# Tidying of semaphore names and waits, and a re-spacing of the cross-attention query projections and softmax sums across the pair loop

A Trainium2 kernel in raw Bass, reviewed for correctness before it was run.

## The reference

~~~python
import numpy as np
import jax
import jax.numpy as jnp
def _softmax(x, axis=-1):
    return jax.nn.softmax(x, axis=axis)
def _gelu(x):
    return jax.nn.gelu(x, approximate=True)
def _silu(x):
    return jax.nn.silu(x)
def _sigmoid(x):
    return jax.nn.sigmoid(x)
def _layernorm(x, axis=-1, eps=1e-05):
    m = jnp.mean(x, axis=axis, keepdims=True)
    v = jnp.var(x, axis=axis, keepdims=True)
    return (x - m) / jnp.sqrt(v + eps)
def _scatter_add(tgt, idx, src, axis=0):
    return tgt.at[idx].add(src)
def _segment_sum(src, seg, n):
    return jax.ops.segment_sum(src, seg, n)
kernel_name = 'mk_decoder_postln_d1_seqx_r8_17ec0c'
def setup_inputs(seed: int=0):
    np.random.seed(seed)
    _w = jnp.asarray
    def _rec_inputs():
        import jax
        import jax.numpy as jnp
        _rk = jax.random.key(seed)
        x = 7.22e-05 + 1 * jax.random.normal(jax.random.fold_in(_rk, 1), (16, 56, 256), jnp.float32)
        _lenS = 56 - jax.random.randint(jax.random.fold_in(_rk, 7), (16,), 0, max(1, 56 // 4) + 1, jnp.int32)
        _lenS2 = 1500 - jax.random.randint(jax.random.fold_in(_rk, 8), (16,), 0, max(1, 1500 // 4) + 1, jnp.int32)
        _ctx_512P = jax.random.normal(jax.random.fold_in(_rk, 11), (16, 16, 64), jnp.float32)
        _ctx_512c = jax.random.dirichlet(jax.random.fold_in(_rk, 511), 0.3 * jnp.ones((16,), jnp.float32), (16, 1500))
        _ctx_512t = jnp.einsum('bsk,bkd->bsd', _ctx_512c, _ctx_512P)
        _ctx_512t = _ctx_512t * jax.lax.rsqrt(jnp.mean(jnp.square(_ctx_512t)) + 1e-12) * 0.953939
        ctx_512 = -0.000514642 + 1.00011 * (_ctx_512t + 0.3 * jax.random.normal(jax.random.fold_in(_rk, 611), (16, 1500, 64), jnp.float32))
        return (x, ctx_512)
    x, ctx_512 = _rec_inputs()
    def _L0_attn_setup():
        import jax, jax.numpy as jnp
        import numpy as np
        import math
        D_MODEL = 256
        N_HEADS = 16
        D_HEAD = 128
        BATCH = 2
        SEQ = 256
        key = jax.random.key(seed)
        ks = jax.random.split(key, 5)
        std = 0.02
        x = jax.random.normal(ks[0], (BATCH, SEQ, D_MODEL), dtype=jnp.float32)
        W_Q = std * jax.random.normal(ks[1], (N_HEADS, D_HEAD, D_MODEL), dtype=jnp.float32)
        W_K = std * jax.random.normal(ks[2], (N_HEADS, D_HEAD, D_MODEL), dtype=jnp.float32)
        W_V = std * jax.random.normal(ks[3], (N_HEADS, D_HEAD, D_MODEL), dtype=jnp.float32)
        W_O = std * jax.random.normal(ks[4], (N_HEADS, D_MODEL, D_HEAD), dtype=jnp.float32)
        return {'x': x, 'W_Q': W_Q, 'W_K': W_K, 'W_V': W_V, 'W_O': W_O}
    _L0_attn_all = _L0_attn_setup()
    _L0_attn_in = {k: v for k, v in _L0_attn_all.items() if k in ('W_Q', 'W_K', 'W_V', 'W_O')}
    del _L0_attn_all
    def _L0_xattn_setup():
        import jax, jax.numpy as jnp
        import numpy as np
        B, S, H, NH, L = (2, 256, 256, 16, 64)
        HD = H // NH
        key = jax.random.key(seed)
        k1, k2, k3, k4, k5 = jax.random.split(key, 5)
        scale = 0.02
        return {'q': jax.random.normal(k1, (B, S, H), dtype=jnp.float32), 'latent_kv': jax.random.normal(k2, (B, S, L), dtype=jnp.float32), 'Wq': jax.random.normal(k3, (H, H), dtype=jnp.float32) * scale, 'Wkv_expand': jax.random.normal(k4, (2 * H, L), dtype=jnp.float32) * scale, 'Wout': jax.random.normal(k5, (H, H), dtype=jnp.float32) * scale}
    _L0_xattn_all = _L0_xattn_setup()
    _L0_xattn_in = {k: v for k, v in _L0_xattn_all.items() if k in ('Wq', 'Wkv_expand', 'Wout')}
    del _L0_xattn_all
    def _L0_ffn_setup():
        import jax, jax.numpy as jnp
        import numpy as np
        B, S, D, K, R = (4, 256, 256, 8, 64)
        key = jax.random.key(seed)
        ks = jax.random.split(key, 7)
        x = jax.random.normal(ks[0], (B, S, D), dtype=jnp.float32)
        U = jax.random.normal(ks[1], (K, D, R), dtype=jnp.float32) * 0.02
        V = jax.random.normal(ks[2], (K, R, D), dtype=jnp.float32) * 0.02
        W1 = jax.random.normal(ks[3], (D, D), dtype=jnp.float32) * 0.02
        b1 = jnp.zeros((D,), dtype=jnp.float32)
        W2 = jax.random.normal(ks[4], (D, K), dtype=jnp.float32) * 0.02
        b2 = jnp.zeros((K,), dtype=jnp.float32)
        return {'x': x, 'U': U, 'V': V, 'W1': W1, 'b1': b1, 'W2': W2, 'b2': b2}
    _L0_ffn_all = _L0_ffn_setup()
    _L0_ffn_in = {k: v for k, v in _L0_ffn_all.items() if k in ('U', 'V', 'W1', 'b1', 'W2', 'b2')}
    del _L0_ffn_all
    return {'x': x, 'ctx_512': ctx_512, 'L0_attn_W_Q': _L0_attn_in['W_Q'], 'L0_attn_W_K': _L0_attn_in['W_K'], 'L0_attn_W_V': _L0_attn_in['W_V'], 'L0_attn_W_O': _L0_attn_in['W_O'], 'L0_xattn_Wq': _L0_xattn_in['Wq'], 'L0_xattn_Wkv_expand': _L0_xattn_in['Wkv_expand'], 'L0_xattn_Wout': _L0_xattn_in['Wout'], 'L0_ffn_U': _L0_ffn_in['U'], 'L0_ffn_V': _L0_ffn_in['V'], 'L0_ffn_W1': _L0_ffn_in['W1'], 'L0_ffn_b1': _L0_ffn_in['b1'], 'L0_ffn_W2': _L0_ffn_in['W2'], 'L0_ffn_b2': _L0_ffn_in['b2']}
def reference(x, ctx_512, L0_attn_W_Q, L0_attn_W_K, L0_attn_W_V, L0_attn_W_O, L0_xattn_Wq, L0_xattn_Wkv_expand, L0_xattn_Wout, L0_ffn_U, L0_ffn_V, L0_ffn_W1, L0_ffn_b1, L0_ffn_W2, L0_ffn_b2):
    import jax
    import jax.numpy as jnp
    def _L0_attn_ref(x, W_Q, W_K, W_V, W_O):
        import jax, jax.numpy as jnp
        import numpy as np
        import math
        D_MODEL = 256
        N_HEADS = 16
        D_HEAD = 128
        BATCH = 2
        SEQ = 256
        d_head = W_Q.shape[1]
        seq_len = x.shape[1]
        scale = 1.0 / math.sqrt(d_head)
        q = jnp.einsum('bsd,hed->bhse', x, W_Q)
        k = jnp.einsum('bsd,hed->bhse', x, W_K)
        v = jnp.einsum('bsd,hed->bhse', x, W_V)
        scores = jnp.einsum('bhse,bhme->bhsm', q, k) * scale
        causal = jnp.triu(jnp.ones((seq_len, seq_len), dtype=bool), k=1)
        scores = jnp.where(causal, jnp.float32(-1000000000.0), scores)
        pattern = jax.nn.softmax(scores, axis=-1)
        z = jnp.einsum('bhsm,bhme->bhse', pattern, v)
        out = jnp.einsum('bhse,hde->bsd', z, W_O)
        return out
    def _L0_xattn_ref(q, latent_kv, Wq, Wkv_expand, Wout):
        import jax, jax.numpy as jnp
        import numpy as np
        B, S, H, NH, L = (2, 256, 256, 16, 64)
        HD = H // NH
        b, sq, _ = q.shape
        sk = latent_kv.shape[1]
        qp = q @ Wq.T
        kv = latent_kv @ Wkv_expand.T
        k, v = jnp.split(kv, 2, axis=-1)
        qh = qp.reshape(b, sq, NH, HD).transpose(0, 2, 1, 3)
        kh = k.reshape(b, sk, NH, HD).transpose(0, 2, 1, 3)
        vh = v.reshape(b, sk, NH, HD).transpose(0, 2, 1, 3)
        inv_sqrt_d = 1.0 / jnp.sqrt(jnp.float32(HD))
        scores = jnp.einsum('bhqd,bhkd->bhqk', qh, kh) * inv_sqrt_d
        causal = jnp.tril(jnp.ones((sq, sk), dtype=bool))
        scores = jnp.where(causal, scores, jnp.finfo(scores.dtype).min)
        attn = jax.nn.softmax(scores, axis=-1)
        out = jnp.einsum('bhqk,bhkd->bhqd', attn, vh)
        out = out.transpose(0, 2, 1, 3).reshape(b, sq, H)
        return out @ Wout.T
    def _L0_ffn_ref(x, U, V, W1, b1, W2, b2):
        import jax, jax.numpy as jnp
        import numpy as np
        B, S, D, K, R = (4, 256, 256, 8, 64)
        h = jax.nn.relu(jnp.einsum('bsd,de->bse', x, W1) + b1)
        alpha = jax.nn.softmax(jnp.einsum('bse,ek->bsk', h, W2) + b2, axis=-1)
        vx = jnp.einsum('krd,bsd->bskr', V, x)
        uvx = jnp.einsum('kdr,bskr->bskd', U, vx)
        out = jnp.einsum('bsk,bskd->bsd', alpha, uvx)
        return out
    x = _layernorm(x + _L0_attn_ref(x, L0_attn_W_Q, L0_attn_W_K, L0_attn_W_V, L0_attn_W_O), axis=-1)
    x = _layernorm(x + _L0_xattn_ref(x, ctx_512, L0_xattn_Wq, L0_xattn_Wkv_expand, L0_xattn_Wout), axis=-1)
    x = _layernorm(x + _L0_ffn_ref(x, L0_ffn_U, L0_ffn_V, L0_ffn_W1, L0_ffn_b1, L0_ffn_W2, L0_ffn_b2), axis=-1)
    return x
_drawn_inputs = setup_inputs
def setup_inputs(seed=0):
    import zlib
    import numpy as np
    out = dict(_drawn_inputs(seed))
    spreads = {'L0_ffn_b1': (0.0, 0.8), 'L0_ffn_b2': (0.0, 0.8)}
    factors = {'L0_attn_W_Q': 7.803,
     'L0_attn_W_K': 7.643,
     'L0_xattn_Wq': 64.0,
     'L0_ffn_U': 3.126,
     'L0_ffn_V': 3.128,
     'L0_ffn_W1': 8.0,
     'L0_ffn_W2': 8.0}
    for name, (base, spread) in spreads.items():
        noise = np.random.default_rng([zlib.crc32(name.encode()), seed]).standard_normal(out[name].shape)
        drawn = base * np.exp(spread * noise) if base else spread * noise
        out[name] = jnp.asarray(drawn.astype(out[name].dtype))
    for name, factor in factors.items():
        out[name] = (out[name] * factor).astype(out[name].dtype)
    return out
~~~

## The kernel before

This version passed the check below.

Parts that the change does not touch are left out, as marked.

~~~python
from contextlib import ExitStack
import concourse.bass as bass
from concourse import mybir
ALU = mybir.AluOpType
ACT = mybir.ActivationFunctionType
AX_X = mybir.AxisListType.X
F32 = mybir.dt.float32
F32R = mybir.dt.float32r
BF16 = mybir.dt.bfloat16
NB, S, D = 16, 56, 256
N = NB * S
P = 128
TILES = N // P
KD = D // P
NH, E = 16, 128
G = 4
NG = NH // G
SLOT = 64
ROWS = SLOT + S
PAIRS = NB // 2
HALF = N // 2
XH, XE, XL = 16, 16, 64
HG = 4
GP = XH // (2 * HG)
HP = XH // 2
EXPERTS, RANK = 8, 64
KR = EXPERTS * RANK // P
EPS = 1e-5
MASKED = -1e30
W = 4 * D
Q_, K_, V_, O_ = range(4)
WARM_UP = 10
ATTN_SCALE = float(E) ** -0.5
XATTN_SCALE = float(XE) ** -0.5
def build(nc, x, xT, weights, ctxT, wk, wv, w2, b1, b2, out):
    with ExitStack() as ctx:
        def sb(name, shape, dt=F32):
            return ctx.enter_context(nc.sbuf_tensor(name, shape, dt))
        def ps(name, shape):
            return ctx.enter_context(nc.psum_tensor(name, shape, F32))
        def sem(name):
            return ctx.enter_context(nc.semaphore(name))
# ... lines 43 to 113 left out
        uw = [t[:, O_, :].rearrange("p (c n) -> p c n", c=KR) for t in (w_h, w_l)]
        b_qk = [ps(f"b_qk{i}", [P, 512]) for i in range(2)]
        b_st = ps("b_st", [P, 2, 512])
        b_s = b_st[:, 0, :]
        b_t = b_st[:, 1, :]
        b_z = ps("b_z", [P, 2, 512])
        b_vo = [ps(f"b_vo{i}", [P, 512]) for i in range(2)]
        z2_bank = b_vo[0][:, 0:2 * 2 * S].rearrange("p (k n) -> p k n", k=KD)
        avT_bank = [b[:].rearrange("p (c n) -> p c n", c=KR) for b in (b_qk[0], b_vo[0])]
        d_x, d_ctx, d_small = sem("d_x"), sem("d_ctx"), sem("d_small")
        d_xT = [sem(f"d_xT{c}") for c in range(2)]
        d_first = [sem(f"d_first{m}") for m in (Q_, K_)]
        d_w = [sem(f"d_w{m}") for m in range(4)]
        zeroed, consts, still_zero = sem("zeroed"), sem("consts"), sem("still_zero")
        x_hi_act, x_hi_dve, x_lo = sem("x_hi_act"), sem("x_hi_dve"), sem("x_lo")
        w_hi = [sem(f"w_hi{m}") for m in range(4)]
        w_lo = [sem(f"w_lo{m}") for m in range(4)]
        qk_ready, qk_evac = sem("qk_ready"), sem("qk_evac")
        s_ready, max_done, sub_done = sem("s_ready"), sem("max_done"), sem("sub_done")
        exp_done, sum_done, recip_done, pn_ready = (
            sem("exp_done"), sem("sum_done"), sem("recip_done"), sem("pn_ready"))
        t_ready, pt_act, pt_dve = sem("t_ready"), sem("pt_act"), sem("pt_dve")
        z_ready, z_hi, z_lo = sem("z_ready"), sem("z_hi"), sem("z_lo")
        v_ready, v_evac = sem("v_ready"), sem("v_evac")
        o_ready, o_added = sem("o_ready"), sem("o_added")
        ctx_hi, ctx_lo = sem("ctx_hi"), sem("ctx_lo")
        keys_ready, keys_staged, k2_dve, k2_pool = (
            sem("keys_ready"), sem("keys_staged"), sem("k2_dve"), sem("k2_pool"))
        values_ready, values_placed = sem("values_ready"), sem("values_placed")
        bn_done, aggr_done, ve_ready, rstd_ready, ln_done = (
            sem("bn_done"), sem("aggr_done"), sem("ve_ready"), sem("rstd_ready"), [sem("ln_dve"), sem("ln_act")])
        nmean_ready, shift_ready = sem("nmean_ready"), sem("shift_ready")
        xT_ready, xT_hi, xT_lo = sem("xT_ready"), sem("xT_hi"), sem("xT_lo")
        q2_zeroed, p2_zeroed = sem("q2_zeroed"), sem("p2_zeroed")
        q2_ready, q2_act, q2_dve = sem("q2_ready"), sem("q2_act"), sem("q2_dve")
        s2_ready, max2_done, sub2_done, exp2_done, sum2_done, recip2_done = (
            sem("s2_ready"), sem("max2_done"), sem("sub2_done"), sem("exp2_done"), sem("sum2_done"),
            sem("recip2_done"))
        pn2_ready, t2_ready, t2_evac = sem("pn2_ready"), sem("t2_ready"), sem("t2_evac")
        z2_ready, z2_hi, z2_lo = sem("z2_ready"), sem("z2_hi"), sem("z2_lo")
        out2_ready, out2_added = sem("out2_ready"), sem("out2_added")
        lgT_ready, lgT_evac = sem("lgT_ready"), sem("lgT_evac")
        h_ready, h_evac, lg_ready, lg_step, lg_exp, alpha_done = (
            sem("h_ready"), sem("h_evac"), sem("lg_ready"), sem("lg_step"), sem("lg_exp"), sem("alpha_done"))
        vx_ready, av_done, avT_ready, avT_hi, avT_lo = (
            sem("vx_ready"), sem("av_done"), sem("avT_ready"), sem("avT_hi"), sem("avT_lo"))
        u_ready, u_added, stored = sem("u_ready"), sem("u_added"), sem("stored")
        def qk_cols(m, i):
            i = i if isinstance(i, slice) else slice(i, i + 1)
            return lambda t: t[:, m, :].rearrange("p (k n) -> p k n", k=KD)[:, :, i.start * E:i.stop * E]
        def half(m, i):
            return lambda t: t[:, m, i * W // 2:(i + 1) * W // 2]
        def w_landed(m, g):
            return (g + 1) * 16
        def ctx_uses(i):
            return (range(0), range(0, 2), range(2, 3), range(3, 4))[i]
        def out2_after(p):
            return {2: 0, 4: 1, 6: 2, 7: 3}.get(p)
        def staged(n):
            return flat(xraw)[:, n * HALF:(n + 1) * HALF]
        def key_blocks(n, rows, r):
            keys = staged(n)[SLOT * rows:SLOT * (rows + 1)].rearrange("p (a r m) -> p a r m", r=2, m=S)[:, :, r, :]
            return keys.unsqueeze(2).broadcast_to([SLOT, 4, HG, S])
        def head_blocks(r):
            return hmask[SLOT * r:SLOT * (r + 1), :].unsqueeze(1).unsqueeze(3).broadcast_to([SLOT, 4, HG, S])
        def value_bank(n):
            return (b_qk[0][:], b_qk[1][:], b_z[:, 0, :], b_z[:, 1, :], b_z[:, 0, :], b_vo[1][:], b_vo[1][:], b_qk[0][:])[n]
        def xT_bank(n):
            return (b_st[:, n % 2, :] if n < 4 else b_vo[1][:]).rearrange("p (k n) -> p k n", k=KD)
        def on_act(layer, j):
            return layer == 1 or (layer, j) in ((0, 0), (2, 0), (2, 1), (2, 2))
        def acts_before(n):
            return sum(on_act(i // 4, i % 4) for i in range(n))
        def normalized(n):
            return (ln_done[1], acts_before(n) + 1) if on_act(n // 4, n % 4) else (ln_done[0], n - acts_before(n) + 1)
        def o_tiles(j):
            return range(2 * j, min(2 * j + 2, TILES))
        block = ctx.enter_context(nc.Block())
        @block.sync
        def _(sp):
            first = [qk_cols(m, slice(0, 1))(raw) for m in (Q_, K_)]
            rest = [qk_cols(m, slice(1, G))(raw) for m in (Q_, K_)]
            cols = [weights[0, m].rearrange("p (k n) -> p k n", k=KD) for m in (Q_, K_)]
            xT_k = xT.rearrange("(k p) b s -> p k b s", p=P)
            sp.dma_start(first[Q_], cols[Q_][:, :, 0:E]).then_inc(d_first[Q_], 16)
            sp.dma_start(xraw[:, :, 0:NB // 2, :], xT_k[:, :, 0:NB // 2, :]).then_inc(d_xT[0], 16)
            sp.dma_start(first[K_], cols[K_][:, :, 0:E]).then_inc(d_first[K_], 16)
            sp.dma_start(xraw[:, :, NB // 2:, :], xT_k[:, :, NB // 2:, :]).then_inc(d_xT[1], 16)
            sp.dma_start(raw[:, V_, :], weights[0, V_]).then_inc(d_w[V_], 16)
            for m in (Q_, K_):
# ... lines 204 to 209 left out
            sp.dma_start(raw[:, O_, :], weights[0, O_]).then_inc(d_w[O_], 16)
            sp.dma_start(w2_s[:], w2).then_inc(d_small, 16)
            sp.dma_start(b1_s[:], b1).then_inc(d_small, 16)
            sp.dma_start(b2_s[:], b2).then_inc(d_small, 16)
            with sp.Fori(1, NG + 1) as g:
                for m in range(4):
                    units = G if m in (Q_, K_) else 2
                    sp.wait_ge(w_hi[m], g * units)
                    sp.wait_ge(w_lo[m], g * units)
# ... lines 219 to 226 left out
        def _(pool):
# ... lines 228 to 256 left out
            def norm(s, first=False):
# ... lines 258 to 260 left out
                pool.tensor_tensor(probn[0:ROWS, :, 0:S], prob[0:ROWS, :, 0:S],
                                   rinv[0:ROWS, :].unsqueeze(2).broadcast_to([ROWS, 8, S]),
                                   ALU.mult).then_inc(pn_ready, 1)
            def split_lo(m, cols, count):
                pool.wait_ge(w_hi[m], count)
# ... lines 266 to 272 left out
            def group(g, first=False):
                for i in range(G):
# ... lines 275 to 290 left out
                    if first:
                        for n in ctx_uses(i):
                            expand_keys(n)
                    else:
                        norm(s)
            group(0, first=True)
            with pool.Fori(1, NG) as g:
                group(g)
            for m in (Q_, K_):
                split_lo(m, qk_cols(m, G - 1), (NG + 1) * G)
            pool.wait_ge(z_ready, 2 * NH)
            pool.memset(q2, 0.0).then_inc(q2_zeroed, 1)
            def inverse_deviation(n):
                t = o_tiles(n % 4)
                pool.wait_ge(ve_ready, n + 1)
                pool.tensor_tensor(rstd[:, t.start:t.stop], veps[:, t.start:t.stop], neg_half[:, 0:len(t)],
                                   ALU.pow).then_inc(rstd_ready, 1)
                if on_act(n // 4, n % 4):
                    cols = slice(t.start, t.stop)
                    pool.wait_ge(rstd_ready, n + 1)
                    pool.wait_ge(nmean_ready, acts_before(n) + 1)
                    pool.tensor_tensor(shift[:, cols], nmean[:, cols], rstd[:, cols], ALU.mult).then_inc(shift_ready, 1)
            inverse_deviation(0)
            inverse_deviation(1)
            for m in (Q_, K_):
                pool.wait_ge(w_lo[m], (NG + 1) * G)
            for t in p2[0:2]:
                pool.memset(t[:, :, S:SLOT], 0.0).then_inc(p2_zeroed, 1)
            inverse_deviation(2)
            inverse_deviation(3)
            def norm2(p):
                pool.wait_ge(recip2_done, p + 1)
                rows = p2[p % 3][0:ROWS, :, 0:S]
                pool.tensor_tensor(rows, rows, rinv2[0:ROWS, p % 2, :].unsqueeze(2).broadcast_to([ROWS, XH, S]),
                                   ALU.mult).then_inc(pn2_ready, 1)
            split_lo(O_, half(O_, 0), NG * 2 + 1)
            split_lo(O_, half(O_, 1), NG * 2 + 2)
            pool.wait_ge(w_lo[O_], NG * 2 + 2)
            pool.memset(p2[2][:, :, S:SLOT], 0.0).then_inc(p2_zeroed, 1)
            for p in range(PAIRS):
                norm2(p)
                if p == 5:
                    inverse_deviation(4)
            for n in range(5, 8):
                inverse_deviation(n)
            for n in range(8, 12):
                inverse_deviation(n)
        @block.scalar
        def _(act):
            def split_first(m):
                act.wait_ge(d_first[m], 16)
                cols = qk_cols(m, 0)
                act.copy(cols(w_h), cols(raw)).then_inc(w_hi[m], 1)
            def split_hi(m, cols, landed):
                act.wait_ge(d_w[m], landed)
                act.copy(cols(w_h), cols(raw)).then_inc(w_hi[m], 1)
            split_first(Q_)
            for c in range(2):
                act.wait_ge(d_xT[c], 16)
                b = slice(c * NB // 2, (c + 1) * NB // 2)
                act.copy(xt_h[:, 0, b, 0:S], xraw[:, 0, b]).then_inc(x_hi_act, 1)
                if c == 0:
                    split_first(K_)
            def evac_qk(s, n):
                act.wait_ge(qk_ready, s * 4 + n + 1)
                dst = (qT, kT)[n % 2]
                act.copy(dst[:, (n // 2) * HALF:(n // 2 + 1) * HALF], b_qk[n % 2][:, 0:HALF]).then_inc(qk_evac, 1)
            def evac_pT(s):
                act.wait_ge(t_ready, s + 1)
# ... lines 360 to 365 left out
            def evac_z_hi(s, i):
                for c in range(2):
                    act.wait_ge(z_ready, s * 2 + c + 1)
                    act.copy(z_h[:, i, c * HALF:(c + 1) * HALF], b_z[:, c, 0:HALF]).then_inc(z_hi, 1)
            def stage_keys(n):
                act.wait_ge(keys_ready, n + 1)
                act.wait_ge(x_lo, 4)
                act.copy(staged(n), b_vo[n % 2][:, 0:HALF]).then_inc(keys_staged, 1)
            def place_values(n):
                act.wait_ge(values_ready, n + 1)
                b = 2 * n
                parts = ((0, 0, 2, b - 1), (1, 0, 2, b)) if n > 0 else ((0, 0, 1, NB - 1), (0, 1, 2, 0), (1, 0, 2, 0))
                for r, start, stop, dst in parts:
                    src = value_bank(n)[SLOT * r:SLOT * r + S, :].rearrange("p (b h r e) -> p b h r e", b=2, h=HP, r=2)
                    ins = act.copy(v2[SLOT * r:SLOT * r + S, dst:dst + stop - start, :, r * XE:(r + 1) * XE],
                                   src[:, start:stop, :, r, :])
                ins.then_inc(values_placed, 1)
            def group(g, first=False):
                for i in range(G):
# ... lines 385 to 408 left out
                    if i == 2:
                        split_hi(V_, half(V_, 1), w_landed(V_, g + 1))
                    if i == 3:
                        split_hi(O_, half(O_, 1), w_landed(O_, g))
                    exp(s)
                    if not begin:
                        evac_z_hi(s - 1, (i - 1) % G)
                    if i == 0:
                        for j in range(PAIRS):
                            act.wait_ge(v_ready, g * PAIRS + j + 1)
                            act.copy(v[0:ROWS, j, :], b_vo[j % 2][0:ROWS, :]).then_inc(v_evac, 1)
                            if first and j in (0, 1):
                                for m in (Q_, K_):
# ... lines 422 to 434 left out
                group(g)
            for m in (Q_, K_):
                split_hi(m, qk_cols(m, G - 1), w_landed(m, NG))
            evac_pT(NH - 1)
            place_values(0)
            evac_z_hi(NH - 1, G - 1)
            def evac_xT(n, dst):
                t = o_tiles(n % 4)
                act.wait_ge(xT_ready, n + 1)
                act.copy(dst[0][:, :, t.start * P:t.stop * P], xT_bank(n)[:, :, 0:len(t) * P]).then_inc(xT_hi, 1)
            def normalize(n):
                act.wait_ge(shift_ready, acts_before(n) + 1)
                for t in o_tiles(n % 4):
                    ins = act.activation(acc[:, t, :], acc[:, t, :], ACT.Identity, bias=shift[:, t:t + 1],
                                         scale=rstd[:, t:t + 1])
                ins.then_inc(ln_done[1], 1)
            def evac_q2(n):
                g, c = n % GP, n // GP
                act.wait_ge(q2_ready, n + 1)
                for odd in range(1 if n < 2 else 2):
                    rows = slice(SLOT * odd, SLOT * (odd + 1))
                    src = b_qk[n % 2][rows, 0:HALF].rearrange("p (a r m) -> p a r m", r=2, m=S)
                    for r in range(2):
                        ins = act.copy(q2[rows, g, r ^ odd, 4 * c:4 * c + 4, SLOT * r:SLOT * r + S], src[:, :, r, :])
                ins.then_inc(q2_act, 1)
            place_values(1)
            place_values(2)
            normalize(0)
            evac_xT(0, x1)
            evac_xT(1, x1)
            place_values(3)
            place_values(4)
            act.wait_ge(q2_zeroed, 1)
            evac_q2(0)
            evac_q2(1)
            evac_xT(2, x1)
            evac_xT(3, x1)
            for h in range(2):
                split_hi(O_, half(O_, h), w_landed(O_, NG))
            def relu(j):
                cols = len(o_tiles(j)) * P
                act.wait_ge(h_ready, j + 1)
                for m in range(KD):
                    ins = act.activation(hT[:, m, 0:cols], b_vo[1][:, m * D:m * D + cols], ACT.Relu,
                                         bias=b1_s[:, m:m + 1])
                ins.then_inc(h_evac, 1)
            def evac_logits(j):
                act.wait_ge(lgT_ready, j + 1)
                cols = slice(0, len(o_tiles(j)) * P)
                act.activation(lgT[:, cols], b_vo[1][0:EXPERTS, cols], ACT.Identity, bias=b2_s[:, 0:1]
                               ).then_inc(lgT_evac, 1)
            def logits_exp(j):
# ... lines 487 to 499 left out
            def evac_z2_hi(p):
                act.wait_ge(z2_ready, p + 1)
                act.copy(z2[0][:, :, p * 2 * S:(p + 1) * 2 * S], z2_bank).then_inc(z2_hi, 1)
            def exp2(p):
                act.wait_ge(sub2_done, 2 * p + 2)
                act.activation(p2[p % 3][0:ROWS, :, 0:S], p2[p % 3][0:ROWS, :, 0:S], ACT.Exp,
                               scale=XATTN_SCALE).then_inc(exp2_done, 1)
            for u in range(PAIRS):
                if u >= 3:
                    evac_pT2(u - 3)
                    evac_z2_hi(u - 3)
                if u == PAIRS - 1:
                    normalize(4)
                    evac_pT2(5)
                exp2(u)
                if u == 0:
                    evac_q2(2)
                    evac_q2(3)
                if u == 1:
                    place_values(5)
                if u == 2:
                    place_values(6)
            act.wait_ge(d_small, 48)
            evac_xT(4, x2)
            place_values(7)
            evac_z2_hi(5)
            relu(0)
            evac_pT2(6)
            normalize(5)
            evac_logits(0)
            evac_pT2(7)
            logits_exp(0)
            evac_z2_hi(6)
# ... lines 533 to 558 left out
        def _(dve):
# ... lines 560 to 587 left out
            def center(s, first=False):
# ... lines 589 to 592 left out
                if not first:
                    dve.wait_ge(pn_ready, s)
                dve.tensor_tensor(prob[0:ROWS, :, 0:S], scores,
                                  mx[0:ROWS, :].unsqueeze(2).broadcast_to([ROWS, 8, S]),
# ... lines 597 to 653 left out
            with dve.Fori(1, NG) as g:
                group(g)
            evac_pT(NH - 1)
            evac_z_lo(NH - 1, G - 1)
            def moments(layer, j, added):
                sem_, count = added
                tiles = o_tiles(j)
                dve.wait_ge(sem_, count)
                for t in tiles:
                    dve.bn_stats(stats[:, t, :], acc[:, t, :]).then_inc(bn_done, 1)
                for t in tiles:
                    dve.wait_ge(bn_done, layer * TILES + t + 1)
                    dve.bn_aggr(mv[:, t, :], stats[:, t, :]).then_inc(aggr_done, 1)
                dve.wait_ge(aggr_done, layer * TILES + tiles.stop)
                dve.tensor_scalar(veps[:, tiles.start:tiles.stop], mv[:, tiles.start:tiles.stop, 1], EPS, None,
                                  ALU.add).then_inc(ve_ready, 1)
                if on_act(layer, j):
                    dve.tensor_scalar(nmean[:, tiles.start:tiles.stop], mv[:, tiles.start:tiles.stop, 0], -1.0,
                                      None, ALU.mult).then_inc(nmean_ready, 1)
            def normalize(layer, j):
                dve.wait_ge(rstd_ready, layer * 4 + j + 1)
                for t in o_tiles(j):
                    ins = dve.tensor_scalar(acc[:, t, :], acc[:, t, :], mv[:, t, 0:1], rstd[:, t:t + 1],
                                            ALU.subtract, ALU.mult)
                ins.then_inc(ln_done[0], 1)
            def evac_xT(n, dst):
                t = o_tiles(n % 4)
                cols = slice(t.start * P, t.stop * P)
                dve.wait_ge(xT_hi, n + 1)
                dve.tensor_tensor(dst[1][:, :, cols], xT_bank(n)[:, :, 0:len(t) * P],
                                  dst[0][:, :, cols].bitcast(F32), ALU.subtract).then_inc(xT_lo, 1)
            def evac_q2(n):
                g, c = n % GP, n // GP
                dve.wait_ge(q2_ready, n + 1)
                src = b_qk[n % 2][SLOT:P, 0:HALF].rearrange("p (a r m) -> p a r m", r=2, m=S)
                for r in range(2):
                    ins = dve.tensor_copy(q2[SLOT:P, g, 1 - r, 4 * c:4 * c + 4, SLOT * r:SLOT * r + S], src[:, :, r, :])
                ins.then_inc(q2_dve, 1)
            def first_norm(j):
                add_o_step(NG - 1, j)
# ... lines 694 to 704 left out
            dve.wait_ge(q2_zeroed, 1)
            evac_q2(0)
            normalize(0, 3)
            evac_q2(1)
            evac_xT(2, x1)
            evac_xT(3, x1)
# ... lines 711 to 717 left out
            def softmax(j):
                nt = len(o_tiles(j))
                dve.wait_ge(lg_ready, j + 1)
                logits = b_vo[1][:, 2 * P:2 * P + nt * EXPERTS].rearrange("p (t e) -> p t e", e=EXPERTS)
                dve.tensor_reduce(lgm[:, 0:nt], logits, AX_X, ALU.max).then_inc(lg_step, 1)
                dve.wait_ge(lg_step, 2 * j + 1)
# ... lines 724 to 734 left out
            def weigh(j):
                dve.wait_ge(alpha_done, 3 * j + 3)
                for n, t in enumerate(o_tiles(j)):
                    dve.wait_ge(vx_ready, t + 1)
                    if t >= 2:
                        dve.wait_ge(avT_ready, t - 1)
                    dve.tensor_tensor(av[:, n, :].rearrange("p (e r) -> p e r", r=RANK),
                                      b_z[:, n, :].rearrange("p (e r) -> p e r", r=RANK),
                                      alpha[:, n, :].unsqueeze(2).broadcast_to([P, EXPERTS, RANK]),
                                      ALU.mult).then_inc(av_done, 1)
            def evac_avT(t):
                n = t % 2
                dve.wait_ge(avT_hi, t + 1)
                dve.tensor_tensor(avT[1][n], avT_bank[n], avT[0][n].bitcast(F32), ALU.subtract).then_inc(avT_lo, 1)
            dve.wait_ge(p2_zeroed, 2)
            dve.wait_ge(pn_ready, NH)
            def sums2(p):
                dve.wait_ge(exp2_done, p + 1)
                dve.tensor_reduce(rs2[0:ROWS, p % 2, :], p2[p % 3][0:ROWS, :, 0:S], AX_X,
                                  ALU.add).then_inc(sum2_done, 1)
            def recip2(p):
                dve.wait_ge(sum2_done, p + 1)
                dve.reciprocal(rinv2[0:ROWS, p % 2, :], rs2[0:ROWS, p % 2, :]).then_inc(recip2_done, 1)
            def half_scores(half):
                return b_z[0:ROWS, half, :].rearrange("p (h m) -> p h m", m=SLOT)[:, :, 0:S]
            def max2(p, half):
                dve.wait_ge(s2_ready, 2 * p + half + 1)
                dve.tensor_reduce(mx2[0:ROWS, p % 2, 8 * half:8 * half + 8], half_scores(half), AX_X,
                                  ALU.max).then_inc(max2_done, 1)
            def sub2(p, half):
                heads = slice(8 * half, 8 * half + 8)
                if p >= 3:
                    dve.wait_ge(t2_ready, p - 2)
                dve.wait_ge(max2_done, 2 * p + half + 1)
                dve.tensor_tensor(p2[p % 3][0:ROWS, heads, 0:S], half_scores(half),
                                  mx2[0:ROWS, p % 2, heads].unsqueeze(2).broadcast_to([ROWS, 8, S]),
                                  ALU.subtract).then_inc(sub2_done, 1)
            def evac_z2_lo(p):
                dve.wait_ge(z2_hi, p + 1)
                cols = slice(p * 2 * S, (p + 1) * 2 * S)
                dve.tensor_tensor(z2[1][:, :, cols], z2_bank, z2[0][:, :, cols].bitcast(F32),
                                  ALU.subtract).then_inc(z2_lo, 1)
            def second_sums(j):
                t = o_tiles(j)
                a = acc[:, t.start:t.stop, :]
                dve.wait_ge(out2_ready, j + 1)
                dve.wait_ge(xT_ready, j + 1)
                dve.tensor_tensor(a, b_qk[1][:, 0:len(t) * D].rearrange("p (t d) -> p t d", d=D), a,
                                  ALU.add).then_inc(out2_added, 1)
            def second_moments(j):
                moments(1, j, (out2_added, j + 1))
            for u in range(PAIRS):
                if u == 2:
                    dve.wait_ge(w_lo[O_], 2 * NG + 2)
                if u == 1:
                    sums2(0)
                    recip2(0)
                max2(u, 0)
                max2(u, 1)
                sub2(u, 0)
                sub2(u, 1)
                if u >= 3:
                    evac_z2_lo(u - 3)
                if u >= 2:
                    sums2(u - 1)
                    recip2(u - 1)
                if (j := out2_after(u - 4)) is not None:
                    second_sums(j)
                    second_moments(j)
            dve.wait_ge(d_small, 48)
            evac_xT(4, x2)
            sums2(7)
            recip2(7)
            second_sums(1)
            evac_z2_lo(5)
            second_moments(1)
            softmax(0)
            evac_z2_lo(6)
            weigh(0)
            evac_xT(5, x2)
            evac_avT(0)
            evac_z2_lo(7)
            for j in (2, 3):
                second_sums(j)
                second_moments(j)
# ... lines 820 to 839 left out
        def _(pe):
            def three(out_, terms, start=True, stop=True, **kw):
                last = None
                steps = [(a, b) for (ah, al), (bh, bl) in terms for a, b in ((ah, bh), (al, bh), (ah, bl))]
                for n, (a, b) in enumerate(steps):
                    last = pe.matmul(out_, a, b, start=(start and n == 0), stop=(stop and n == len(steps) - 1), **kw)
                return last
            def qk(s, i, first=False, between=lambda c: None):
                for c in range(2):
# ... lines 849 to 874 left out
            def transposes(s):
                pe.wait_ge(pn_ready, s + 1)
                for t in range(4):
                    mm = pe.transpose(b_t[0:ROWS, t * P:t * P + ROWS],
# ... lines 879 to 976 left out
            def latent_values(n):
                if n == 5:
                    pe.wait_ge(o_added, NG * 4)
                elif n in (4, 6):
                    pe.wait_ge(values_placed, n - 1 if n == 4 else n)
                elif n == 7:
                    pe.wait_ge(q2_act, 3)
# ... lines 984 to 994 left out
            pe.wait_ge(w_lo[O_], 2 * NG)
            pe.wait_ge(z_lo, (NH - 2) * 2)
            for j in range(2):
                project_heads(NG - 1, j, range(0, 2), last=False)
            transposes(NH - 1)
            latent_values(0)
            pv(NH - 1, G - 1, NG - 1)
            pe.wait_ge(z_lo, (NH - 1) * 2)
            for j in range(2):
                project_heads(NG - 1, j, range(2, 3), first=False, last=False)
            latent_values(1)
            def transpose_x(n):
# ... lines 1007 to 1015 left out
                mm.then_inc(xT_ready, 1)
            def queries(n):
                g, c = n % GP, n // GP
                pe.wait_ge(xT_lo, 2 * c + 2)
# ... lines 1020 to 1022 left out
                cols = slice(c * HALF, (c + 1) * HALF)
                three(b_qk[n % 2][:, 0:HALF],
                      [(tuple(w[:, k, g * P:(g + 1) * P] for w in wq2), tuple(x[:, k, cols] for x in x1))
                       for k in range(KD)]).then_inc(q2_ready, 1)
            pe.wait_ge(z_lo, NH * 2)
            for j in range(2):
                project_heads(NG - 1, j, range(3, 4), first=False)
# ... lines 1030 to 1038 left out
            pe.wait_ge(w_lo[Q_], (NG + 1) * G)
            queries(0)
            queries(1)
            transpose_x(2)
            transpose_x(3)
            def scores2(p):
                if p == 0:
                    pe.wait_ge(values_placed, 5)
                pe.wait_ge(q2_act, 2 * (p // 4) + 2)
                pe.wait_ge(q2_dve, 2)
                for half in range(2):
                    if p > 0:
                        pe.wait_ge(sub2_done, 2 * p + half - 1)
                    pe.matmul(b_z[:, half, :].rearrange("p (a m) -> p a m", m=SLOT)[:, :, 0:S], ident_b[:],
                              mask[:, :, 0:S], start=True, stop=False, skip_group_check=True)
                    for y in range(2):
                        mm = pe.matmul(b_z[0:ROWS, half, y * D:(y + 1) * D].rearrange("p (h m) -> p h m", m=SLOT)[:, :, 0:S],
                                       q2[:, half, y, p, :], k2[:, half, y, p, :, :], start=False, stop=True,
                                       skip_group_check=True)
                    mm.then_inc(s2_ready, 1)
            def transposes2(p):
                pe.wait_ge(pn2_ready, p + 1)
                if p == 2:
                    pe.wait_ge(p2_zeroed, 3)
                if p > 0:
                    pe.wait_ge(t2_evac, p)
                for h in range(HP):
                    mm = pe.transpose(b_st[0:ROWS, h // 4, (h % 4) * P:(h % 4) * P + ROWS],
                                      p2[p % 3][0:ROWS, 2 * h:2 * h + 2, :].rearrange("p a m -> p (a m)")[:, 0:ROWS],
                                      ident[0:ROWS, 0:ROWS])
                mm.then_inc(t2_ready, 1)
            def pv2(p):
# ... lines 1071 to 1074 left out
                for k, r, q in ((k, r, q) for k in range(KD) for r in range(2) for q in range(4)):
                    h = 4 * k + q
                    place = h ^ (HG // 2) if r == 1 else h
                    mm = pe.matmul(z2_bank[q * 2 * XE:(q + 1) * 2 * XE, k, r * S:(r + 1) * S],
                                   v2[0:ROWS, 2 * p + r, h, :], pT2[p % 2][0:ROWS, place, SLOT * r:SLOT * r + S],
                                   start=True, stop=True)
                mm.then_inc(z2_ready, 1)
            def out2(p, j):
# ... lines 1083 to 1085 left out
                for i, t in enumerate(o_tiles(j)):
                    cols = slice(t * P, (t + 1) * P)
                    mm = three(b_qk[1][:, i * D:(i + 1) * D],
                               [(tuple(z[:, k, cols] for z in z2), tuple(w[:, k, :] for w in wout))
                                for k in range(KD)])
# ... lines 1091 to 1100 left out
            def ranks(t):
                if t >= 2:
                    pe.wait_ge(av_done, t - 1)
                three(b_z[:, t % 2, :], [(tuple(x[:, k, t * P:(t + 1) * P] for x in x2),
                                          tuple(w[:, k, :] for w in vw)) for k in range(KD)]).then_inc(vx_ready, 1)
            def logits(j):
                pe.wait_ge(h_evac, j + 1)
                cols = slice(0, len(o_tiles(j)) * P)
                for k in range(KD):
                    mm = pe.matmul(b_vo[1][0:EXPERTS, cols], w2_s[:, k, :], hT[:, k, cols], start=(k == 0),
                                   stop=(k == KD - 1))
                mm.then_inc(lgT_ready, 1)
            def transpose_logits(j):
                pe.wait_ge(lgT_evac, j + 1)
                for n in range(len(o_tiles(j))):
                    mm = pe.transpose(b_vo[1][:, 2 * P + n * EXPERTS:2 * P + (n + 1) * EXPERTS],
                                      lgT[:, n * P:(n + 1) * P], ident[0:EXPERTS, 0:EXPERTS])
                mm.then_inc(lg_ready, 1)
# ... lines 1119 to 1124 left out
                mm.then_inc(avT_ready, 1)
            def experts(t):
                j, n = t // 2, t % 2
                if n == 0 and j >= 2:
                    pe.wait_ge(u_added, j - 1)
                pe.wait_ge(avT_lo, t + 1)
                mm = three(b_st[:, j % 2, n * D:(n + 1) * D],
                           [(tuple(a[n][:, c, :] for a in avT), tuple(w[:, c, :] for w in uw)) for c in range(KR)])
                if t + 1 == o_tiles(j).stop:
                    mm.then_inc(u_ready, 1)
            pe.wait_ge(w_lo[K_], (NG + 1) * G)
            pe.wait_ge(k2_dve, 8)
            pe.wait_ge(k2_pool, 8)
            for u in range(PAIRS):
                scores2(u)
                if u == 0:
                    queries(2)
                    queries(3)
                if u == 1:
                    latent_values(5)
                if u == 2:
                    latent_values(6)
                if u >= 3:
                    pv2(u - 3)
                if (j := out2_after(u - 4)) is not None:
                    out2(u - 4, j)
                if u >= 2:
                    transposes2(u - 2)
            pe.wait_ge(d_small, 48)
            latent_values(7)
            pe.wait_ge(values_placed, 7)
            transpose_x(4)
            out2(4, 1)
# ... lines 1158 to 1206 left out
def lay_out(inputs):
# ... lines 1208 to 1220 left out
    return {
# ... lines 1222 to 1225 left out
        "wk": np.tile(wk.T.reshape(XL, GP, P), (2, 1, 1)),
        "wv": np.tile(wv.T, (2, 1)),
# ... lines 1228 to 1231 left out
def kernel(**inputs):
# ... lines 1233 to 1237 left out
    aps = {n: nc.dram_tensor(n, a.shape, mybir.dt.from_np(a.dtype), kind="ExternalInput").ap()
           for n, a in arrays.items()}
    out = nc.dram_tensor("out", (N, D), F32, kind="ExternalOutput").ap()
# ... lines 1241 to 1244 left out
~~~

## The change

The change spreads the two remaining cross-attention query projections over the first two pair steps, so that the scores of pair 1 do not queue behind both of them. Their evacuation on ScalarE is spread the same way. On VectorE the first pair's row sums and reciprocals take the same place in the loop as every later pair's, and two waits judged redundant are dropped. The rest is tidying: the two layer-norm semaphores get plain names, two adjacent Pool loops merge, and long lines are split.

~~~diff
--- before.py
+++ after.py
@@ -139,10 +139,11 @@
         ctx_hi, ctx_lo = sem("ctx_hi"), sem("ctx_lo")
         keys_ready, keys_staged, k2_dve, k2_pool = (
             sem("keys_ready"), sem("keys_staged"), sem("k2_dve"), sem("k2_pool"))
         values_ready, values_placed = sem("values_ready"), sem("values_placed")
-        bn_done, aggr_done, ve_ready, rstd_ready, ln_done = (
-            sem("bn_done"), sem("aggr_done"), sem("ve_ready"), sem("rstd_ready"), [sem("ln_dve"), sem("ln_act")])
+        bn_done, aggr_done, ve_ready, rstd_ready = (
+            sem("bn_done"), sem("aggr_done"), sem("ve_ready"), sem("rstd_ready"))
+        ln_dve, ln_act = sem("ln_dve"), sem("ln_act")
         nmean_ready, shift_ready = sem("nmean_ready"), sem("shift_ready")
         xT_ready, xT_hi, xT_lo = sem("xT_ready"), sem("xT_hi"), sem("xT_lo")
         q2_zeroed, p2_zeroed = sem("q2_zeroed"), sem("p2_zeroed")
         q2_ready, q2_act, q2_dve = sem("q2_ready"), sem("q2_act"), sem("q2_dve")
@@ -176,17 +177,18 @@
             return keys.unsqueeze(2).broadcast_to([SLOT, 4, HG, S])
         def head_blocks(r):
             return hmask[SLOT * r:SLOT * (r + 1), :].unsqueeze(1).unsqueeze(3).broadcast_to([SLOT, 4, HG, S])
         def value_bank(n):
-            return (b_qk[0][:], b_qk[1][:], b_z[:, 0, :], b_z[:, 1, :], b_z[:, 0, :], b_vo[1][:], b_vo[1][:], b_qk[0][:])[n]
+            return (b_qk[0][:], b_qk[1][:], b_z[:, 0, :], b_z[:, 1, :], b_z[:, 0, :], b_vo[1][:], b_vo[1][:],
+                    b_qk[0][:])[n]
         def xT_bank(n):
             return (b_st[:, n % 2, :] if n < 4 else b_vo[1][:]).rearrange("p (k n) -> p k n", k=KD)
         def on_act(layer, j):
             return layer == 1 or (layer, j) in ((0, 0), (2, 0), (2, 1), (2, 2))
         def acts_before(n):
             return sum(on_act(i // 4, i % 4) for i in range(n))
         def normalized(n):
-            return (ln_done[1], acts_before(n) + 1) if on_act(n // 4, n % 4) else (ln_done[0], n - acts_before(n) + 1)
+            return (ln_act, acts_before(n) + 1) if on_act(n // 4, n % 4) else (ln_dve, n - acts_before(n) + 1)
         def o_tiles(j):
             return range(2 * j, min(2 * j + 2, TILES))
         block = ctx.enter_context(nc.Block())
         @block.sync
@@ -330,11 +332,9 @@
             for p in range(PAIRS):
                 norm2(p)
                 if p == 5:
                     inverse_deviation(4)
-            for n in range(5, 8):
-                inverse_deviation(n)
-            for n in range(8, 12):
+            for n in range(5, 12):
                 inverse_deviation(n)
         @block.scalar
         def _(act):
             def split_first(m):
@@ -446,9 +446,9 @@
                 act.wait_ge(shift_ready, acts_before(n) + 1)
                 for t in o_tiles(n % 4):
                     ins = act.activation(acc[:, t, :], acc[:, t, :], ACT.Identity, bias=shift[:, t:t + 1],
                                          scale=rstd[:, t:t + 1])
-                ins.then_inc(ln_done[1], 1)
+                ins.then_inc(ln_act, 1)
             def evac_q2(n):
                 g, c = n % GP, n // GP
                 act.wait_ge(q2_ready, n + 1)
                 for odd in range(1 if n < 2 else 2):
@@ -511,11 +511,10 @@
                 if u == PAIRS - 1:
                     normalize(4)
                     evac_pT2(5)
                 exp2(u)
-                if u == 0:
-                    evac_q2(2)
-                    evac_q2(3)
+                if u < 2:
+                    evac_q2(2 + u)
                 if u == 1:
                     place_values(5)
                 if u == 2:
                     place_values(6)
@@ -674,9 +673,9 @@
                 dve.wait_ge(rstd_ready, layer * 4 + j + 1)
                 for t in o_tiles(j):
                     ins = dve.tensor_scalar(acc[:, t, :], acc[:, t, :], mv[:, t, 0:1], rstd[:, t:t + 1],
                                             ALU.subtract, ALU.mult)
-                ins.then_inc(ln_done[0], 1)
+                ins.then_inc(ln_dve, 1)
             def evac_xT(n, dst):
                 t = o_tiles(n % 4)
                 cols = slice(t.start * P, t.stop * P)
                 dve.wait_ge(xT_hi, n + 1)
@@ -746,9 +745,8 @@
                 n = t % 2
                 dve.wait_ge(avT_hi, t + 1)
                 dve.tensor_tensor(avT[1][n], avT_bank[n], avT[0][n].bitcast(F32), ALU.subtract).then_inc(avT_lo, 1)
             dve.wait_ge(p2_zeroed, 2)
-            dve.wait_ge(pn_ready, NH)
             def sums2(p):
                 dve.wait_ge(exp2_done, p + 1)
                 dve.tensor_reduce(rs2[0:ROWS, p % 2, :], p2[p % 3][0:ROWS, :, 0:S], AX_X,
                                   ALU.add).then_inc(sum2_done, 1)
@@ -785,24 +783,20 @@
                 moments(1, j, (out2_added, j + 1))
             for u in range(PAIRS):
                 if u == 2:
                     dve.wait_ge(w_lo[O_], 2 * NG + 2)
-                if u == 1:
-                    sums2(0)
-                    recip2(0)
                 max2(u, 0)
                 max2(u, 1)
                 sub2(u, 0)
                 sub2(u, 1)
                 if u >= 3:
                     evac_z2_lo(u - 3)
-                if u >= 2:
+                if u >= 1:
                     sums2(u - 1)
                     recip2(u - 1)
                 if (j := out2_after(u - 4)) is not None:
                     second_sums(j)
                     second_moments(j)
-            dve.wait_ge(d_small, 48)
             evac_xT(4, x2)
             sums2(7)
             recip2(7)
             second_sums(1)
@@ -1051,9 +1045,10 @@
                         pe.wait_ge(sub2_done, 2 * p + half - 1)
                     pe.matmul(b_z[:, half, :].rearrange("p (a m) -> p a m", m=SLOT)[:, :, 0:S], ident_b[:],
                               mask[:, :, 0:S], start=True, stop=False, skip_group_check=True)
                     for y in range(2):
-                        mm = pe.matmul(b_z[0:ROWS, half, y * D:(y + 1) * D].rearrange("p (h m) -> p h m", m=SLOT)[:, :, 0:S],
+                        dst = b_z[0:ROWS, half, y * D:(y + 1) * D].rearrange("p (h m) -> p h m", m=SLOT)
+                        mm = pe.matmul(dst[:, :, 0:S],
                                        q2[:, half, y, p, :], k2[:, half, y, p, :, :], start=False, stop=True,
                                        skip_group_check=True)
                     mm.then_inc(s2_ready, 1)
             def transposes2(p):
@@ -1136,11 +1131,10 @@
             pe.wait_ge(k2_dve, 8)
             pe.wait_ge(k2_pool, 8)
             for u in range(PAIRS):
                 scores2(u)
-                if u == 0:
-                    queries(2)
-                    queries(3)
+                if u < 2:
+                    queries(2 + u)
                 if u == 1:
                     latent_values(5)
                 if u == 2:
                     latent_values(6)
~~~

## The check

The check is the build for the chip, then a run in the instruction-level simulator with its race detector on. The run must end, and the outputs must be finite and agree with the reference within bounds. The ways it can end:

A. it passes
B. a data race: two accesses to the same memory (SBUF, PSUM or DRAM) that nothing orders, a PSUM bank conflict among them
C. a semaphore race: a wait that different increments can meet, or an increment or clear that is not ordered with a wait and can change what the wait sees
D. deadlock or hang: instructions wait on each other for ever, whether the build finds the cycle, the simulator stops, or the run times out
E. NaN or inf turns up in an output or on the way
F. wrong values: finite, but they differ from the reference by more than the check allows
G. a read of memory that was never written or still holds another tile's data, or an access out of bounds
H. the build refuses the kernel: no space, an operand or instruction that the hardware rules do not allow, or a check of the builder such as low-precision accumulation
I. the chip stops the program with an error

## The review, before the run

**Removed wait `dve.wait_ge(pn_ready, NH)`.** This is one of the two removals that could expose a race, if `p2` or the small softmax tiles share storage with what Pool's last `norm` touches.
- `dve.wait_ge(p2_zeroed, 2)` remains. Pool raises it only after `pool.wait_ge(z_ready, 2 * NH)`.
- The last `z_ready` comes from PE's `pv(NH-1, ...)`, issued after `transposes(NH - 1)`, which holds `pe.wait_ge(pn_ready, s + 1)`, that is NH.
- So completion of norm 15, not just its issue, precedes DVE's first `sub2`. The loose ordering between Pool cores does not matter, because the chain runs through a completion semaphore.

**Removed wait `dve.wait_ge(d_small, 48)`.** The DMAs fill `w2_s`, `b1_s` and `b2_s`.
- The visible readers are `logits` on PE and `relu` and `evac_logits` on ACT. Both engines keep their own wait for 48.
- DVE's next instruction is `evac_xT(4, x2)`, which waits `xT_hi` 5. ACT raises that after its own `d_small` wait, so even a hidden DVE reader later on would be ordered.

**`queries(3)` moved to u=1.**
- It writes `b_qk[1]`. The previous readers are `evac_q2(1)` on ACT and DVE. `scores2(0)` has already waited `q2_act` 2 and `q2_dve` 2, so the bank is free whatever the hidden lines of `queries` wait for.
- The next writer is `out2(2, 0)` at u=6. `scores2(4)` waits `q2_act` 2*1+2 = 4 first, so `evac_q2(3)` has drained the bank.
- `b_qk[0]` is rewritten by `latent_values(7)` after `q2_act` 3, which is `evac_q2(2)`.
- The consumers are pairs 4 to 7. `evac_q2(3)` writes `q2[..., 4:8, ...]`, while `scores2(1..3)` read pairs 1 to 3, so the bytes are disjoint.
- The read of `x1` and `wq2` is now later. `place_values(5)` still follows `evac_q2(3)` on ACT. `pT2` and `z2` are written only after `transposes2(0)` and `pv2(0)`, both later than `queries(3)` on PE.
- `sub2(1)` can now overlap this read. However, Pool already clears parts of `p2[1]` without ordering against the queries, so the passing version could not have shared that storage with `x1`.

**Deadlock, walked with numbers.**
- PE u=0: `scores2(0)`, then `queries(2)`. The latter needs `xT_lo` 4, met by DVE's `evac_xT(2)` and `evac_xT(3)` before its loop.
- PE u=1: `scores2(1)` needs `sub2_done` 1 and 2, then `queries(3)`, then `latent_values(5)`.
- ACT: `exp2(0)` needs `sub2_done` 2, `evac_q2(2)` needs `q2_ready` 3, `exp2(1)` needs `sub2_done` 4, `evac_q2(3)` needs `q2_ready` 4, and `place_values(5)` needs `values_ready` 6. PE issues the scores behind `sub2_done` and raises these `q2_ready` and `values_ready` counts in the same order.
- DVE u=1: `max2(1)` and `sub2(1)` depend on `scores2(1)` only. `sums2(0)` then needs `exp2_done` 1.
- PE first needs `pn2_ready` 1 in `transposes2(0)` at u=2, after `scores2(2)`, which needs `sub2_done` 3 and 4. No cycle forms.

**`sums2(0)`/`recip2(0)` after `sub2(1)`.** `rs2`, `rinv2` and `mx2` alternate on `p % 2`. `recip2(2)` rewrites `rinv2` slot 0 at u=3, after `sub2(3)` waited `t2_ready` 1. That implies `pn2_ready` 1, so Pool has read the slot. `sums2` still runs once for each p from 0 to 7: 0 to 6 in the loop and 7 after it.

**Counts.** `q2_act` and `q2_ready` still reach 4. Pool's `range(5, 12)` is the two former loops joined. `ln_dve` and `ln_act` carry the former list elements with the same totals.

**Build.** `dst[:, :, 0:S]` is the same access pattern as before. A use of `ln_done` in an unseen line would fail as an undefined name, but all visible uses go through `normalized` or the two renamed increments.

**Numerics.** No operand, dtype or accumulation order changes, and no read becomes uninitialised.

**Least trusted place:** the later read in `queries(3)`, together with the storage sharing hidden in the omitted allocations.

A 93%, B 2.5%, C 0.5%, D 1.5%, E 0.3%, F 0.7%, G 0.5%, H 0.9%, I 0.1%

Forecast: A

## The result

The version passed the check.

## Why

The version passes because every wait that was dropped had a longer chain behind it, and every instruction that moved still sits before its consumer and after its producer.

**`dve.wait_ge(pn_ready, NH)` dropped.** DVE still has `dve.wait_ge(p2_zeroed, 2)`. In Pool's order the memsets that raise `p2_zeroed` stand after `pool.wait_ge(z_ready, 2 * NH)`. The last `z_ready` comes from `pv(NH - 1, ...)`, which PE issues after `transposes(NH - 1)`, and that waits `pn_ready` for `s + 1`, which is 16. So the sixteenth normalisation has completed before the first `sub2`. Dropping the `p2_zeroed` wait as well would have cut this chain, though DVE's earlier `dve.wait_ge(q2_zeroed, 1)` comes from a Pool memset behind the same `z_ready` wait (not run).

**`dve.wait_ge(d_small, 48)` dropped.** DVE's next instruction, `evac_xT(4, x2)`, waits `xT_hi` 5. ACT raises that after its own `act.wait_ge(d_small, 48)`. The visible readers of the small tensors are on ACT and PE, which both keep their waits.

**`queries(3)` and `evac_q2(3)` at u=1.**
- Bank: `scores2(0)` waited `q2_act` 2 and `q2_dve` 2, so `b_qk[1]` was drained before `queries(3)` writes it. Its next visible writer, `out2(2, 0)`, comes at u=6, behind `scores2(4)`, which waits `q2_act` 4.
- Bytes: `evac_q2(3)` fills pairs 4 to 7 of `q2`, while `scores2(1)` to `scores2(3)` read pairs 1 to 3.
- Progress: on PE, `queries(3)` stands before `latent_values(6)`, which waits `values_placed` 6. On ACT, `evac_q2(3)` stands before `place_values(5)`, which makes the sixth increment. PE has issued the query before it waits on the placement, so no cycle closes.
- Slips (not run): with `queries(3)` at u=3 and `evac_q2(3)` left at u=1, PE would wait in `latent_values(6)` for ACT, and ACT in `evac_q2(3)` for PE. With `evac_q2(3)` at u=4, `exp2(4)` would stand in front of it and need `scores2(4)`, which needs `q2_act` 4.

**`sums2(0)` after `sub2(1)`.** `sub2(u)` waits `t2_ready` u-2 from u=3 on. That needs `recip2(u-3)`, which DVE issued two trips earlier under the new `if u >= 1:`. Slot reuse holds too: `recip2(2)` rewrites slot 0 at u=3, after `sub2(3)` waited `t2_ready` 1, and that implies Pool's `norm2(0)` has read it. A lag of three trips in place of one would put `recip2(u-3)` behind the `sub2(u)` that depends on it, and deadlock (not run).

**Counts.** `q2_ready` and `q2_act` end at 4, `sums2` runs once for each of eight pairs, and `range(5, 12)` equals the two joined loops. `ln_dve` and `ln_act` replace the list elements one for one.

**What is not settled.** `sub2(1)` used to follow `queries(3)` through `scores2(1)`; now the two may overlap. The printed lines do not show whether `p2[1]` shares storage with `x1` or `wq2`. The check passed with the race detector on, so no race was reported there; that does not show the layout. Nothing shown says whether the new spacing is faster.

## On a chip

The run shows order and values, not speed, so any gain from the spacing is open (nothing shown). The dropped `pn_ready` wait leans on a completion semaphore rather than on Pool's program order, and the Trainium skill's "GPSIMD Engine Reference" says completion means that all eight cores' writes have landed, so that chain should carry over; no chip run is shown.

## The review in hindsight

The forecast was right. Two steps decided it: tracing each dropped wait to a surviving chain, `p2_zeroed` back through `z_ready` to `pn_ready`, and `xT_hi` 5 back to ACT's `d_small` wait; and walking the first trips of PE, ACT and DVE with numbers.

One step is weaker than it reads. To close the overlap of `sub2(1)` with `queries(3)`, the review says "Pool already clears parts of `p2[1]` without ordering against the queries". For `queries(3)` the visible lines do give an order. It waits `xT_lo` 4. DVE raises that after `normalize(0, 3)`, which waits `rstd_ready` 4, and Pool raises that in `inverse_deviation(3)`, written after the memsets of `p2[0:2]`. Only the first two queries lack a visible order against the clear.

The step also covers only the padding columns `S:SLOT`, not the score columns that `sub2` writes, and it concludes about `x1` while `wq2` is read as well. The conclusion survives because the race detector found nothing. The review did name this read and the hidden allocations as the least trusted place.

## What to carry to other kernels

When a wait is deleted as redundant, write out the chain of completion semaphores that replaces it, back to the producer, and check that every engine that reads or overwrites the data has such a chain. When an instruction moves to a later loop trip, list what used to be ordered behind it, since those accesses may now overlap it. Then check that on each engine its producer still comes before any wait that depends on it.
